# A change to a kernel

A Trainium2 kernel in raw Bass. Each change is traced through the code before it is run; then its result is given, and at the end why.

## The inputs

From the reference program:

~~~python
kernel_name = 'mk_flamingo_gated_d2_seqx_r4_37dd46'
~~~

The reference program's inputs, by name, type and shape:

~~~text
x: float32 [32, 256, 256]
ctx_1024: float32 [32, 256, 256]
g_xattn: float32 [2]
g_ffn: float32 [2]
L0_xattn_Wq: float32 [256, 256]
L0_xattn_bq: float32 [256]
L0_xattn_Wk: float32 [256, 256]
L0_xattn_bk: float32 [256]
L0_xattn_Wv: float32 [256, 256]
L0_xattn_bv: float32 [256]
L0_ffn_w1: float32 [1024, 256]
L0_ffn_b1: float32 [1024]
L0_ffn_w2: float32 [256, 1024]
L0_ffn_b2: float32 [256]
L1_ffn_gate_w: float32 [8, 256]
L1_ffn_lb_bias: float32 [8]
L1_ffn_w1: float32 [8, 256, 256]
L1_ffn_w2: float32 [8, 256, 256]
L1_ffn_cfc: float32 [256, 256]
L1_ffn_cproj: float32 [256, 256]
~~~

## The kernel

This version passes the check below. Parts that the changes do not touch are left out, as marked.

~~~python
from contextlib import ExitStack
import numpy as np
import concourse.bass as bass
from concourse import mybir
from concourse.alu_op_type import AluOpType as ALU
ACT = mybir.ActivationFunctionType
AX = mybir.AxisListType
F32 = mybir.dt.float32
BF16 = mybir.dt.bfloat16
P = 128
B, S, D = 32, 256, 256
PAIR = 2
STEPS = B // PAIR
TILES = PAIR * S // P
TOK = PAIR * S
F = 1024
H, DK = 16, 16
E = 8
EPS = 1e-5
MAGIC = 1.5 * 2.0 ** 23
LOGISTIC_R, LOGISTIC_STEPS = 3.9, 10
FILLS_A = (
    [("dft_ctx", m, "act") for m in range(2)]
    + [("dft_q", m, "act") for m in range(2)]
    + [("proj_q", 0, "dve"), ("proj_q", 1, "act")]
    + [("proj_kv", 0, "dve"), ("proj_kv", 1, "act"), ("proj_kv", 2, "dve"), ("proj_kv", 3, "act")]
    + [("inverse", c, "dve") for c in range(2)]
)
FILLS_B = (
# ... lines 30 to 39 left out
    + [("logits", 0, "dve")]
)
ORDER = [
    ("b", "centre"), ("e", "gates"), ("e", 0), ("e", 1), ("a", "stats"), ("e", 2), ("a", "ctx"),
    ("b", "int1"), ("a", "sig"), ("e", 3), ("b", "ffn1_0"), ("a", "logistic0"), ("b", "gelu0"), ("e", 4),
    ("b", "gelu1"), ("b", "ffn1_1"), ("a", "logistic1"), ("e", 5), ("b", "gelu2"), ("a", "logistic2"), ("e", 6),
    ("b", "gelu3"), ("a", "query"), ("b", "int2_cols"), ("a", "dft"), ("e", 7), ("b", "int2"), ("b", "ffn2"),
    ("a", "proj"), ("b", "qpad"), ("a", "ham00"), ("e", 8), ("b", "query_T"), ("a", "ham01"),
    ("b", "max0"), ("a", "ham02"), ("e", 9), ("b", "max1"), ("a", "ham03"), ("e", 10), ("b", "max2"),
    ("a", "ham04"), ("b", "max3"), ("a", "ham05"), ("e", 11), ("b", "max4"), ("a", "ham06"), ("b", "max5"),
    ("e", 12), ("b", "shift"), ("a", "ham07"), ("b", "exp0"), ("a", "ham10"), ("b", "exp1"), ("a", "ham11"),
    ("b", "exp2"), ("a", "ham12"), ("e", 13), ("b", "mix0"), ("a", "ham13"), ("e", 14), ("b", "mix1"),
    ("b", "exp3"), ("a", "ham14"), ("b", "exp4"), ("a", "ham15"), ("a", "ham16"), ("b", "exp5"), ("a", "ham17"),
    ("e", 15), ("b", "mix2"), ("e", 16), ("e", 17), ("b", "mix3"), ("a", "inverse"), ("b", "y"), ("e", 18),
    ("a", "values"), ("b", "moe"), ("e", 19), ("b", "logits"),
]
WOVEN = {13: (0, 0, 24), 14: (0, 24, 48), 15: (1, 0, 16), 16: (1, 16, 32), 17: (1, 32, 48)}
class Ring:
    def __init__(self, fills, banks, s_full, s_drained):
        self.fills, self.banks, self.s_full, self.s_drained = fills, banks, s_full, s_drained
        self.index = {f[:2]: j for j, f in enumerate(fills)}
        self.total = {e: sum(f[2] == e for f in fills) for e in s_drained}
    def bank(self, key):
        return self.banks[self.index[key] % len(self.banks)]
    def wait_full(self, eng, it, key):
        eng.wait_ge(self.s_full, it * len(self.fills) + self.index[key] + 1)
    def wait_drained(self, eng, it, key):
        j = self.index[key]
        e = self.fills[j][2]
        eng.wait_ge(self.s_drained[e], it * self.total[e] + sum(f[2] == e for f in self.fills[:j]) + 1)
    def wait_free(self, eng, it, key):
        n, banks = self.index[key], len(self.banks)
        bank, n = n % banks, n - 1
        while n % len(self.fills) % banks != bank:
            n -= 1
        if n >= 0:
            self.wait_drained(eng, it, self.fills[n][:2])
        elif not first(it):
            self.wait_drained(eng, it - 1, self.fills[n][:2])
def first(it):
    return isinstance(it, int) and it == 0
def attention_round(n):
    r, g = n // 4, n % 4
    return (g, [2 * r, 2 * r + 1], 256) if r < 2 else (g, [0, 1, 2, 3], 128)
def build(nc, x, ctx_in, ctx_t, gains, wq_t, wkv_t, bias_qkv, w1_t, b1, w2_t, b2, gate_t, lb,
# ... lines 85 to 89 left out
    with ExitStack() as stack:
        def sb(name, shape, dt=F32):
            return stack.enter_context(nc.sbuf_tensor(name, shape, dt))
        def sem(name):
            return stack.enter_context(nc.semaphore(name))
# ... lines 95 to 102 left out
        wkv_sb = sb("wkv_sb", [P, 2, 512])
        bias_sb = sb("bias_sb", [P, 3, 256])
# ... lines 105 to 109 left out
        lb_sb = sb("lb_sb", [P, E])
# ... lines 111 to 122 left out
        q_sb = sb("q_sb", [P, TILES, D])
# ... lines 124 to 133 left out
        spec_kv = sb("spec_kv", [P, 2, 2, 4, P])
# ... lines 135 to 138 left out
        dc_t = prod_sb[:, 0:1024].rearrange("p (m b k) -> p m b k", m=2, b=PAIR)
# ... lines 140 to 142 left out
        int2 = big[:, 4096:6144].bitcast(BF16).rearrange("p (t f) -> p t f", t=TILES)
# ... lines 144 to 151 left out
        int1 = q_t16[:, 0:2, :].rearrange("p c n -> p (c n)").rearrange("p (t d) -> p t d", t=TILES)
# ... lines 153 to 160 left out
        VE, RSTD = st_b[:, 0, :], st_b[:, 1, :]
        lg = sb("lg", [P, TILES, E])
        zb = sb("zb", [P, TILES, E])
# ... lines 164 to 167 left out
        def psum(name):
            return stack.enter_context(nc.psum_tensor(name, [P, 512], F32))
        A = Ring(FILLS_A, [psum(f"a{n}") for n in range(2)], sem("s_a_full"),
                 {"act": sem("s_a_drained_act"), "dve": sem("s_a_drained_dve")})
        Bb = Ring(FILLS_B, [psum(f"b{n}") for n in range(4)], sem("s_b_full"),
                  {"act": sem("s_b_drained_act"), "dve": sem("s_b_drained_dve")})
# ... lines 174 to 176 left out
        s_dve_a, s_dve_b, s_pool_a, s_pool_b = (sem(n) for n in ("s_dve_a", "s_dve_b", "s_pool_a", "s_pool_b"))
# ... lines 178 to 183 left out
        s_cols_a, s_cols_b = sem("s_cols_a"), sem("s_cols_b")
# ... lines 185 to 187 left out
        s_int1, s_int2 = sem("s_int1"), sem("s_int2")
# ... lines 189 to 191 left out
        s_y, s_gex, s_lg = (sem(n) for n in ("s_y", "s_gex", "s_lg"))
        s_up, s_relu, s_sq, s_down, s_acc = (sem(n) for n in ("s_up", "s_relu", "s_sq", "s_down", "s_acc"))
        N_CONST = 18
        ROUND = 2 * (E + 1)
        def before(it):
            return (it + 1) * ROUND
        def run(eng, stage_a, stage_b, expert, woven=None):
            def one(i, a=True, b=True, e=True):
                for kind, name in ORDER:
                    if kind == "a" and a:
                        stage_a(i, name)
                    if kind == "b" and b:
                        stage_b(i - 1, name)
                    if kind == "e" and woven and name in WOVEN:
                        woven(i, name, b, e)
                    elif kind == "e" and e:
                        expert(i - 2, name)
# ... lines 209 to 224 left out
            def load_rows(it):
                if not first(it):
                    A.wait_drained(sp, it - 1, ("inverse", 1))
                sp.dma_start(x_sb[:], x_v[:, bass.ds(it * TILES, TILES), :]).then_inc(s_x_in, 16)
                if not first(it):
                    A.wait_full(sp, it - 1, ("dft_ctx", 1))
                    sp.wait_ge(s_v1, it)
                sp.dma_start(ctx_sb[:], ctx_v[:, bass.ds(it * TILES, TILES), :]).then_inc(s_ctx_in, 16)
            def load_keys(it):
                if first(it):
                    sp.wait_ge(s_keys_set, 1)
                else:
                    Bb.wait_full(sp, it - 1, ("exp", 23))
                for g in range(4):
                    for b in range(PAIR):
                        sp.dma_start(k_t[32 * g:32 * g + DK, g % 2, :, b * S:(b + 1) * S],
                                     kt_v[g][:, :, bass.ds(it * PAIR + b, 1), :].rearrange("j c b t -> j c (b t)")
                                     ).then_inc(s_kt_in, 16)
            def store(it):
                sp.wait_ge(s_acc, before(it + 1))
                sp.dma_start(out_v[:, bass.ds(it * TILES, TILES), :], xacc[:]).then_inc(s_stored, 16)
# ... lines 246 to 260 left out
        def _(pe):
# ... lines 262 to 318 left out
            def pad_transposes(it, kind):
                for c in range(4):
                    Bb.wait_free(pe, it, (kind, c))
                    for t in range(TILES):
                        last = nc.tensor.transpose(Bb.bank((kind, c))[:, t * 128:(t + 1) * 128],
                                                   q_pad[:, t, 4 * c:4 * c + 4, :].rearrange("p h j -> p (h j)"),
                                                   ident_sb[:])
                    last.then_inc(Bb.s_full, 1)
            def transform(it, kind, rows):
                for m in range(2):
                    A.wait_free(pe, it, (kind, m))
                    for b in range(PAIR):
                        for t in range(2):
                            last = mm(A.bank((kind, m))[:, b * 256:(b + 1) * 256],
                                      rows[:, 2 * b + t, m * 128:(m + 1) * 128], dft_sb[:, t, :],
                                      start=t == 0, stop=t == 1)
                    last.then_inc(A.s_full, 1)
            def stage_a(it, name):
                if name == "ctx":
                    pe.wait_ge(s_ctx_in, 16 * it + 16)
                    transform(it, "dft_ctx", ctx_sb)
                elif name == "dft":
                    pe.wait_ge(s_qtok, it + 1)
                    transform(it, "dft_q", q_sb)
                elif name == "proj":
                    A.wait_drained(pe, it, ("dft_q", 1))
                    for kc in range(2):
                        A.wait_free(pe, it, ("proj_q", kc))
                        for b in range(PAIR):
                            for m in range(2):
                                last = mm(A.bank(("proj_q", kc))[:, b * 256:(b + 1) * 256],
                                          dq_t[:, m, b, kc * 128:(kc + 1) * 128], wq_sb[:, m, :],
                                          start=m == 0, stop=m == 1)
                        last.then_inc(A.s_full, 1)
                    for b in range(PAIR):
                        for kc in range(2):
                            key = ("proj_kv", 2 * b + kc)
                            A.wait_free(pe, it, key)
                            for m in range(2):
                                last = mm(A.bank(key)[:, :], dc_t[:, m, b, kc * 128:(kc + 1) * 128], wkv_sb[:, m, :],
                                          start=m == 0, stop=m == 1)
                            last.then_inc(A.s_full, 1)
                elif name == "inverse":
                    pe.wait_ge(s_ham, 2 * it + 2)
                    for c in range(2):
                        A.wait_free(pe, it, ("inverse", c))
                        for part in range(2):
                            last = mm(A.bank(("inverse", c))[:, :], idft_sb[:, part, c * 128:(c + 1) * 128],
                                      spec_q[:, 2 * part, :, :].rearrange("p c n -> p (c n)"),
                                      start=part == 0, stop=part == 1)
                        last.then_inc(A.s_full, 1)
            def stage_b(it, name):
                if name == "int1":
# ... lines 372 to 374 left out
                    for c in range(2):
                        for t in range(TILES):
                            last = nc.tensor.transpose(tp[:, c, t * 128:(t + 1) * 128],
                                                       int1[:, t, c * 128:(c + 1) * 128], ident16_sb[:])
                    last.then_inc(Bb.s_full, 1)
                elif name in ("ffn1_0", "ffn1_1"):
                    if name == "ffn1_0":
                        Bb.wait_drained(pe, it, ("int1_T", 0))
                    for t in (0, 1) if name == "ffn1_0" else (2, 3):
                        for f in range(2):
                            key = ("ffn1", 2 * t + f)
                            Bb.wait_free(pe, it, key)
                            for c in range(2):
                                last = mm(Bb.bank(key)[:, :], int1_t[:, c, t * 128:(t + 1) * 128],
                                          w1_q[:, c, f * 512:(f + 1) * 512], start=c == 0, stop=c == 1)
                            last.then_inc(Bb.s_full, 1)
                elif name == "int2":
                    for t in range(TILES):
                        pe.wait_ge(s_int2, it * TILES + t + 1)
                        Bb.wait_free(pe, it, ("int2_T", t))
                        tp = Bb.bank(("int2_T", t))[:, :].bitcast(BF16).rearrange("p (c n) -> p c n", c=8)
                        for c in range(8):
                            last = nc.tensor.transpose(tp[:, c, :], int2[:, t, c * 128:(c + 1) * 128], ident16_sb[:])
                        last.then_inc(Bb.s_full, 1)
                elif name == "ffn2":
                    for t in range(TILES):
                        key = ("ffn2", t // 2)
                        if t % 2 == 0:
                            Bb.wait_free(pe, it, key)
                        Bb.wait_drained(pe, it, ("int2_T", t))
                        for c in range(8):
                            last = mm(Bb.bank(key)[:, (t % 2) * 256:(t % 2 + 1) * 256],
                                      int2_t[:, c, t * 128:(t + 1) * 128], w2_q[:, c, :], start=c == 0, stop=c == 7)
                        if t % 2:
                            last.then_inc(Bb.s_full, 1)
                elif name == "query_T":
                    pe.wait_ge(s_qpad, it + 1)
# ... lines 412 to 441 left out
            def expert(it, k, between=lambda: None):
                if k == "gates":
                    return
                if k < ROUND:
                    if k == 0:
                        Bb.wait_drained(pe, it, ("moe_T", 1))
                    pe.wait_ge(s_relu, before(it) + k)
                    e, m = k // 2, k % 2
                    for c in range(2):
                        last = mm(up_ps[:, :], moe1_sb[:, c, e * 256 + m * 128:e * 256 + (m + 1) * 128],
                                  y_t[:, c, :], start=c == 0, stop=c == 1)
                        if c:
                            last.then_inc(s_up, 1)
                        between()
                if k >= 2:
                    p, half = (k - 2) // 2, k % 2
                    pe.wait_ge(s_sq, it * ROUND + 2 * p + 2)
                    pe.wait_ge(s_acc, before(it) + k - 2)
                    for t in (2 * half, 2 * half + 1):
                        for m in range(2):
                            last = mm(down_ps[:, (t % 2) * 256:(t % 2 + 1) * 256],
                                      relu_sb[:, p % 2, m, t * 128:(t + 1) * 128],
                                      moe2_sb[:, m, p * 256:(p + 1) * 256], start=m == 0, stop=m == 1)
                            if t % 2 and m:
                                last.then_inc(s_down, 1)
                            between()
            def woven(i, k, b, e):
                batch, at, past = WOVEN[k]
                if not e and b:
                    mix(i - 1, batch, at, past)
                elif not b:
                    expert(i - 2, k) if e else None
                else:
                    shares = [at + (past - at) * n // 6 for n in range(7)]
                    done = iter(zip(shares, shares[1:]))
                    expert(i - 2, k, lambda: mix(i - 1, batch, *next(done)))
            run(pe, stage_a, stage_b, expert, woven)
        @block.scalar
        def _(act):
            act.sem_inc(s_relu, ROUND)
            act.wait_ge(s_const, 16 * N_CONST)
            nc.scalar.activation(tgain[:], gains_sb[:], ACT.Tanh).then_inc(s_prep_act, 1)
            def drain(ring, it, key, out_ap, in_ap, scale=1.0, func=ACT.Copy):
                ring.wait_full(act, it, key)
                nc.scalar.activation(out_ap, in_ap, func, scale=scale).then_inc(ring.s_drained["act"], 1)
            def flat(ap):
                return ap.rearrange("p b k -> p (b k)")
            def stage_a(it, name):
                if name == "ctx":
                    if not first(it):
                        act.wait_ge(s_ham, 2 * it)
                    for m in range(2):
                        drain(A, it, ("dft_ctx", m), flat(dc_t[:, m]), A.bank(("dft_ctx", m))[:, :], scale=scale_mem)
                elif name == "sig":
                    act.wait_ge(s_cols_a, 2 * it + 1)
                    nc.scalar.activation(EXPN, NRM, ACT.Exp, scale=-float(np.sqrt(D))).then_inc(s_expn, 1)
                elif name == "dft":
                    for m in range(2):
                        drain(A, it, ("dft_q", m), flat(dq_t[:, m]), A.bank(("dft_q", m))[:, :])
                elif name == "proj":
                    drain(A, it, ("proj_q", 1), spec_q[:, 2, :, :].rearrange("p c (b n) -> p c b n", b=PAIR),
                          A.bank(("proj_q", 1))[:, :].rearrange("p (b c n) -> p c b n", b=PAIR, c=4))
                    for b in range(PAIR):
                        drain(A, it, ("proj_kv", 2 * b + 1),
                              spec_kv[:, 1, :, :, b * 64:(b + 1) * 64].rearrange("p v c n -> p (v c) n"),
                              A.bank(("proj_kv", 2 * b + 1))[:, :].rearrange("p (v n) -> p v n", n=64))
            def stage_b(it, name):
                if name == "int1":
                    drain(Bb, it, ("int1_T", 0), int1_t.rearrange("p c n -> p (c n)"),
                          Bb.bank(("int1_T", 0))[:, :].bitcast(BF16))
                elif name.startswith("gelu"):
                    t = int(name[4])
                    Bb.wait_drained(act, it, ("ffn1", 2 * t + 1))
                    nc.scalar.activation(hid[:, t, :], hid[:, t, :], ACT.Gelu).then_inc(s_gelu, 1)
                    act.wait_ge(s_gelu, it * TILES + t + 1)
                    nc.scalar.activation(int2[:, t, :], hid[:, t, :], ACT.Square,
                                         accum_out=SS[:, t:t + 1]).then_inc(s_square, 1)
                elif name == "int2":
                    for t in range(TILES):
                        drain(Bb, it, ("int2_T", t), int2_t[:, :, t * 128:(t + 1) * 128],
                              Bb.bank(("int2_T", t))[:, :].bitcast(BF16).rearrange("p (c n) -> p c n", c=8))
                elif name == "ffn2":
                    act.wait_ge(s_kt_in, 16 * 4 * PAIR * (it + 1))
                    if not first(it):
                        Bb.wait_full(act, it - 1, ("row_max", 23))
                    for par in range(2):
                        nc.scalar.activation(k_t16[:, par], k_t[:, par], ACT.Copy).then_inc(s_kt16, 1)
                elif name == "query_T":
                    for c in range(4):
                        drain(Bb, it, ("query_T", c), q_t16[:, c, :], Bb.bank(("query_T", c))[:, :])
                elif name == "shift":
                    for c in range(4):
                        drain(Bb, it, ("shifted_T", c), q_t[:, c, :], Bb.bank(("shifted_T", c))[:, :])
                elif name.startswith("exp"):
                    if name == "exp3":
                        Bb.wait_full(act, it, ("mix", 1))
                    for n in range(4 * int(name[3]), 4 * int(name[3]) + 4):
                        drain(Bb, it, ("exp", n), probs[:, n % 12, :], Bb.bank(("exp", n))[:, :], func=ACT.Exp)
                elif name == "moe":
                    for m in range(2):
                        drain(Bb, it, ("moe_T", m), y_t[:, m, :], Bb.bank(("moe_T", m))[:, :])
            def expert(it, k):
                if k == "gates":
                    act.wait_ge(s_lg, it + 1)
                    nc.scalar.activation(gex[:], lg[:], ACT.Exp, scale=-1.0).then_inc(s_gex, 1)
                    return
                if k >= ROUND:
                    return
                e, m = k // 2, k % 2
                act.wait_ge(s_down, before(it) + (2 * (e - 1) if e >= 2 else 0))
                act.wait_ge(s_up, it * ROUND + k + 1)
                nc.scalar.activation(relu_sb[:, e % 2, m, :], up_ps[:, :], ACT.Relu).then_inc(s_relu, 1)
            run(act, stage_a, stage_b, expert)
        @block.gpsimd
        def _(eng):
# ... lines 557 to 559 left out
                def wait_ge(s, value):
                    g.wait_ge(s, value)
                    if not isinstance(value, int):
                        g.sem_inc(s_rider, 1)
            class Chain:
                def __init__(self, s, n):
                    self.s, self.n, self.base, self.k = s, n, 0, 0
                def start(self, it):
                    self.base, self.k = it * self.n, 0
                def __call__(self, ins):
                    self.k += 1
                    ins.then_inc(self.s, 1)
                    pool.wait_ge(self.s, self.base + self.k)
            link_a, link_b = Chain(s_pool_a, counts["pool_a"]), Chain(s_pool_b, counts["pool_b"])
            g.memset(v1[:], 1.0)
# ... lines 575 to 585 left out
            def pw(o, i, which):
                return g.tensor_tensor(o, i, powers[:, which, :], ALU.pow)
            def quant_cols(mx, rr, k, sc, deq):
                link_b(g.tensor_tensor(CL, mx, rr, ALU.mult))
                link_b(g.tensor_scalar(CL, CL, 1e-5, None, ALU.max))
                g.tensor_scalar(sc, CL, deq[:, 0:1], None, ALU.mult)
                link_b(pw(INV, CL, 2))
                link_b(g.tensor_tensor(INV, INV, rr, ALU.mult))
                return g.tensor_scalar(k, INV, 127.0, None, ALU.mult)
            def row_zero(it, n):
                left = spec_q
                link_a(g.tensor_copy(left[:, 1], left[:, 0]))
                link_a(g.tensor_copy(left[0:1, 1], left[0:1, 2]))
                g.memset(left[0:1, 2], 0.0).then_inc(s_row0, 1)
            def stage_a(it, name):
                if name == "stats":
                    link_a.start(it)
                    pool.wait_ge(s_stats_a, it + 1)
                    link_a(g.tensor_scalar(VE_A, mv_a[:, :, 1], EPS, None, ALU.add))
                    pw(RSTD_A, VE_A, 0)
                    link_a(pw(SD, mv_a[:, :, 1], 1))
                    g.tensor_tensor(NRM, SD, RSTD_A, ALU.mult).then_inc(s_cols_a, 1)
                elif name.startswith("logistic"):
                    r = int(name[8:])
                    if r == 0:
                        pool.wait_ge(s_sig, it + 1)
                    for _ in range(4 * r, min(4 * r + 4, LOGISTIC_STEPS)):
                        g.tensor_scalar(OMS, SIG, -1.0, 1.0, ALU.mult, ALU.add)
                        link_a(g.tensor_scalar(RS, SIG, LOGISTIC_R, None, ALU.mult))
                        link_a(g.tensor_tensor(SIG, RS, OMS, ALU.mult))
                    if r == 2:
                        link_a(g.tensor_scalar(MOD, SIG, 0.1, 1.0 - 0.05, ALU.mult, ALU.add))
                        link_a(g.tensor_tensor(MOD, MOD, wave_sb[:, :], ALU.mult))
                        g.tensor_tensor(ROWS, MOD, RSTD_A, ALU.mult).then_inc(s_cols_a, 1)
                elif name == "proj":
                    A.wait_drained(pool, it, ("proj_q", 0))
                    A.wait_drained(pool, it, ("proj_q", 1))
                    row_zero(it, 0)
                elif name == "ham10":
                    pool.wait_ge(s_ham, 2 * it + 1)
                    row_zero(it, 1)
                elif name == "values":
                    if not first(it):
                        Bb.wait_full(pool, it - 1, ("mix", 3))
                    pool.wait_ge(s_ctx_in, 16 * it + 16)
                    g.tensor_copy(v1[:, :, :, 0:DK], ctx_sb[:, :, :].rearrange("p t (h j) -> p t h j", h=H)).then_inc(s_v1, 1)
                    counts["pool_a_seen"] = link_a.k
            def stage_b(it, name):
                if name == "centre":
                    link_b.start(it)
                    pool.wait_ge(s_stats_b, 4 * it + 1)
                    link_b(g.tensor_scalar(VE, mv_b[:, :, 1], EPS, None, ALU.add))
                    link_b(pw(RSTD, VE, 0))
                    link_b(g.tensor_tensor(MS, mv_b[:, :, 1], RSTD, ALU.mult))
                    link_b(g.tensor_tensor(MS, MS, RSTD, ALU.mult))
                    link_b(g.tensor_scalar(MS, MS, EPS, None, ALU.add))
                    link_b(pw(R1, MS, 0))
                    link_b(g.tensor_tensor(RR, R1, RSTD, ALU.mult))
                    quant_cols(MX, RR, K1, SC1, deq1).then_inc(s_cols_b, 1)
                elif name == "int2_cols":
                    pool.wait_ge(s_square, it * TILES + TILES)
                    link_b(g.tensor_scalar(MS, SS, 1.0 / F, EPS, ALU.mult, ALU.add))
                    link_b(pw(R1, MS, 0))
                    pool.wait_ge(s_stats_b, 4 * it + 2)
                    quant_cols(MX2, R1, K2, SC2, deq2).then_inc(s_cols_b, 1)
                elif name in ("qpad", "y"):
                    pool.wait_ge(s_stats_b, 4 * it + (3 if name == "qpad" else 4))
                    if name == "qpad":
                        if not first(it):
                            Bb.wait_full(pool, it - 1, ("shifted_T", 3))
                        g.memset(q_pad[:, :, :, DK:DK + 1], 0.0).then_inc(s_zero, 1)
                    link_b(g.tensor_scalar(VE, mv_b[:, :, 1], EPS, None, ALU.add))
                    pw(RSTD, VE, 0).then_inc(s_cols_b, 1)
                    if name == "y":
                        counts["pool_b_seen"] = link_b.k
            def expert(it, k):
                if k == "gates" or k >= ROUND:
                    return
                pool.wait_ge(s_relu, before(it) + k + 1)
                r = relu_sb[:, k // 2 % 2, k % 2, :]
                g.tensor_tensor(r, r, r, ALU.mult).then_inc(s_sq, 1)
            run(g, stage_a, stage_b, expert)
        @block.vector
        def _(dve):
            v = nc.vector
            n_prep = [0]
            def prep(ins):
                n_prep[0] += 1
                ins.then_inc(s_dve_a, 1)
                dve.wait_ge(s_dve_a, n_prep[0])
# ... lines 676 to 698 left out
            class Chain:
                def __init__(self, s, n, start):
                    self.s, self.n, self.offset, self.base, self.k = s, n, start, 0, 0
                def start(self, it):
                    self.base, self.k = self.offset + it * self.n, 0
                def __call__(self, ins):
                    self.k += 1
                    ins.then_inc(self.s, 1)
                    dve.wait_ge(self.s, self.base + self.k)
            link_a = Chain(s_dve_a, counts["dve_a"], n_prep[0])
            link_b = Chain(s_dve_b, counts["dve_b"], 0)
            link_gates = Chain(s_dve_gates, counts["dve_gates"], 0)
            def row_stats(src, bn, mv, link):
                for t in range(TILES):
                    last = v.bn_stats(bn[:, t, :], src[:, t, :])
                link(last)
                v.sem_inc(s_rider, 1)
                for t in range(TILES):
                    last = v.bn_aggr(mv[:, t, :], bn[:, t, :])
                return last
            def products(left, right):
                return (left.unsqueeze(2).broadcast_to([P, 4, 4, P]), right.unsqueeze(1).broadcast_to([P, 4, 4, P]))
            def hamilton(it, n, piece):
                right = spec_kv[:, :, n]
                T = prod[:, 0]
# ... lines 724 to 745 left out
            def stage_a(it, name):
                if name == "stats":
                    link_a.start(it)
                    dve.wait_ge(s_x_in, 16 * it + 16)
                    row_stats(x_sb, bn_a, mv_a, link_a).then_inc(s_stats_a, 1)
                elif name == "sig":
                    dve.wait_ge(s_expn, it + 1)
                    link_a(v.tensor_scalar(ONE_E, EXPN, 1.0, None, ALU.add))
                    v.reciprocal(SIG, ONE_E).then_inc(s_sig, 1)
                elif name == "query":
                    dve.wait_ge(s_stats_a, it + 1)
                    dve.wait_ge(s_cols_a, 2 * it + 2)
                    for t in range(TILES):
                        last = v.tensor_scalar(q_sb[:, t, :], x_sb[:, t, :], mv_a[:, t, 0:1], ROWS[:, t:t + 1],
                                               ALU.subtract, ALU.mult)
                    last.then_inc(s_qtok, 1)
                elif name == "proj":
                    A.wait_full(dve, it, ("proj_q", 0))
                    bq = bias_sb[:, 0, :].rearrange("p (c n) -> p c n", c=4).unsqueeze(2).broadcast_to([P, 4, PAIR, 64])
                    v.tensor_tensor(spec_q[:, 0].rearrange("p c (b n) -> p c b n", b=PAIR),
                                    A.bank(("proj_q", 0))[:, :].rearrange("p (b c n) -> p c b n", b=PAIR, c=4),
                                    bq, ALU.add).then_inc(A.s_drained["dve"], 1)
                    for b in range(PAIR):
                        A.wait_full(dve, it, ("proj_kv", 2 * b))
                        v.tensor_tensor(
                            spec_kv[:, 0, :, :, b * 64:(b + 1) * 64].rearrange("p v c n -> p (v c) n"),
                            A.bank(("proj_kv", 2 * b))[:, :].rearrange("p (v n) -> p v n", n=64),
                            bias_sb[:, 1:3, :].rearrange("p v (c n) -> p (v c) n", n=64), ALU.add
                        ).then_inc(A.s_drained["dve"], 1)
                elif name.startswith("ham"):
                    n, piece = int(name[3]), int(name[4])
                    if (n, piece) == (0, 0):
                        A.wait_drained(dve, it, ("proj_kv", 2))
                        A.wait_drained(dve, it, ("proj_kv", 3))
                    hamilton(it, n, piece)
                elif name == "inverse":
                    for c in range(2):
                        A.wait_full(dve, it, ("inverse", c))
                        att = A.bank(("inverse", c))[:, :].rearrange("p (c b n) -> p c b n", c=4, b=PAIR)
                        for b in range(PAIR):
                            t = 2 * b + c
                            last = v.scalar_tensor_tensor(
                                x1_sb[:, t, :].rearrange("p (c n) -> p c n", c=4), att[:, :, b, :], tgain[:, 0:1],
                                x_sb[:, t, :].rearrange("p (c n) -> p c n", c=4), ALU.mult, ALU.add)
                        last.then_inc(A.s_drained["dve"], 1)
                    A.wait_drained(dve, it, ("inverse", 1))
                    counts["dve_a_seen"] = link_a.k
            def drained(ins):
                return ins.then_inc(Bb.s_drained["dve"], 1)
            def stage_b(it, name):
                if name == "centre":
# ... lines 797 to 799 left out
                        last = v.tensor_scalar(q_sb[:, t, :], x1_sb[:, t, :], mv_b[:, t, 0:1], None, ALU.subtract)
                    link_b(last)
                    v.tensor_reduce(MX, q_sb[:], AX.X, ALU.max, apply_absolute_value=True).then_inc(s_stats_b, 1)
                elif name == "int1":
                    dve.wait_ge(s_cols_b, 4 * it + 1)
                    for t in range(TILES):
                        last = v.tensor_scalar(q_sb[:, t, :], q_sb[:, t, :], K1[:, t:t + 1], MAGIC, ALU.mult, ALU.add)
                    link_b(last)
                    v.tensor_scalar(int1, q_sb[:], MAGIC, None, ALU.subtract).then_inc(s_int1, 1)
                elif name in ("ffn1_0", "ffn1_1"):
                    for t in (0, 1) if name == "ffn1_0" else (2, 3):
# ... lines 811 to 858 left out
                elif name.startswith("mix"):
# ... lines 860 to 868 left out
                    if n == TILES - 1:
                        row_stats(xw, bn_b, mv_b, link_b).then_inc(s_stats_b, 1)
                elif name == "y":
                    dve.wait_ge(s_stats_b, 4 * it + 4)
# ... lines 873 to 875 left out
                                               ALU.subtract, ALU.mult)
                    last.then_inc(s_y, 1)
                    counts["dve_b_seen"] = link_b.k
            def gates(it):
                link_gates.start(it)
                Bb.wait_full(dve, it, ("logits", 0))
                drained(v.tensor_copy(lg[:], Bb.bank(("logits", 0))[:, 0:TILES * E].rearrange("p (t e) -> p t e", e=E)))
                Bb.wait_drained(dve, it, ("logits", 0))
                v.tensor_tensor(zb[:], lg[:], lb_sb[:].unsqueeze(1).broadcast_to([P, TILES, E]), ALU.add).then_inc(s_lg, 1)
                dve.wait_ge(s_lg, it + 1)
                zj = zb[:].unsqueeze(2).broadcast_to([P, TILES, E, E])
                ze = zb[:].unsqueeze(3).broadcast_to([P, TILES, E, E])
                v.tensor_tensor(cmp_gt, zj, ze, ALU.is_gt)
                link_gates(v.tensor_tensor(cmp_eq, zj, ze, ALU.is_equal))
                tie_b = tie_sb[:].rearrange("p e j -> p (e j)").unsqueeze(1).broadcast_to([P, TILES, E * E])
                eq = cmp_eq.rearrange("p t e j -> p t (e j)")
                link_gates(v.tensor_tensor(eq, eq, tie_b, ALU.mult))
                link_gates(v.tensor_tensor(cmp_gt, cmp_gt, cmp_eq, ALU.add))
                link_gates(v.tensor_reduce(rank[:], cmp_gt, AX.X, ALU.add))
                dve.wait_ge(s_gex, it + 1)
                link_gates(v.tensor_scalar(gex[:], gex[:], 1.0, None, ALU.add))
                link_gates(v.reciprocal(gex[:], gex[:]))
                link_gates(v.scalar_tensor_tensor(gate[:], rank[:], 1.5, gex[:], ALU.is_lt, ALU.mult))
                link_gates(v.tensor_reduce(gsum[:], gate[:], AX.X, ALU.add))
                link_gates(v.tensor_scalar(gsum[:], gsum[:], 1e-6, None, ALU.add))
                link_gates(v.reciprocal(gsum[:], gsum[:]))
                link_gates(v.tensor_scalar(gsum[:], gsum[:], tgain[:, 3:4], None, ALU.mult))
                link_gates(v.tensor_tensor(gate[:], gate[:], gsum[:].unsqueeze(2).broadcast_to([P, TILES, E]), ALU.mult))
                counts["dve_gates_seen"] = link_gates.k
            def expert(it, k):
                if k == "gates":
                    gates(it)
                    return
                if k < 2:
                    return
                p, half = (k - 2) // 2, k % 2
                if p == 0:
                    dve.wait_ge(s_stored, 16 * (it + 1))
                else:
                    dve.wait_ge(s_acc, before(it) + 2 * (p - 1) + half + 1)
                dve.wait_ge(s_down, before(it) + k - 1)
                for t in (2 * half, 2 * half + 1):
                    w = gate[:, t, p:p + 1] if p < E else tgain[:, 3:4]
                    last = v.scalar_tensor_tensor(xacc[:, t, :], down_ps[:, (t % 2) * 256:(t % 2 + 1) * 256], w,
                                                  (xw if p == 0 else xacc)[:, t, :], ALU.mult, ALU.add)
                last.then_inc(s_acc, 1)
# ... lines 922 to 936 left out
def _shape_constants():
# ... lines 938 to 942 left out
    wave = np.tile(wave.reshape(2, P).T, (1, PAIR)).astype(np.float32)
# ... lines 944 to 946 left out
    sig = lambda z: 1 / (1 + np.exp(-z))
    mem = sum(w * (0.9 * 0.5 + 0.1 * sig(z)) for w, z in ((0.4, 0.7), (0.3, 0.8), (0.3, 0.6)))
    tie = np.tile((np.arange(E)[None, :] < np.arange(E)[:, None]).astype(np.float32), (P, 1, 1)).reshape(P, E, E)
    return dict(dft=fwd.reshape(2, P, S).transpose(1, 0, 2), idft=back.transpose(1, 0, 2), wave=wave,
                masks=masks, ident=np.eye(P, dtype=np.float32), tie=tie), float(mem)
def kernel(**inp):
# ... lines 953 to 956 left out
    def rows(m):
        return m.reshape(-1, P, m.shape[-1]).transpose(1, 0, 2)
    def spread(vec):
        return np.broadcast_to(vec, (P, vec.size))
# ... lines 961 to 975 left out
    for name, arr in arrays.items():
        arr = np.ascontiguousarray(arr)
        feeds[f"in_{name}"] = arr
        aps[name] = nc.dram_tensor(f"in_{name}", arr.shape, mybir.dt.from_np(arr.dtype), kind="ExternalInput").ap()
    out = nc.dram_tensor("out_x", (B, S, D), F32, kind="ExternalOutput").ap()
    counts = {"dve_a": 16, "dve_b": 19, "dve_gates": 12, "pool_a": 28, "pool_b": 19}
# ... lines 982 to 986 left out
~~~

## The check

Each version is built for the chip and then run in the instruction-level simulator with its race detector on. The run must end, and the outputs must be finite and agree with the reference within bounds. A version can fail by a data race, a semaphore race, a deadlock, NaN or inf, wrong values, a read of memory that it has not written, or a refusal by the build. The simulator fills memory that was never written with NaN and refuses most reads of bytes that still belong to an earlier tile.

## Change 1, to the kernel above

~~~diff
--- before.py
+++ after.py
@@ -20,9 +20,9 @@
 MAGIC = 1.5 * 2.0 ** 23
 LOGISTIC_R, LOGISTIC_STEPS = 3.9, 10
 FILLS_A = (
-    [("dft_ctx", m, "act") for m in range(2)]
-    + [("dft_q", m, "act") for m in range(2)]
+    [("dft_q", m, "act") for m in range(2)]
     + [("proj_q", 0, "dve"), ("proj_q", 1, "act")]
+    + [("dft_ctx", m, "act") for m in range(2)]
     + [("proj_kv", 0, "dve"), ("proj_kv", 1, "act"), ("proj_kv", 2, "dve"), ("proj_kv", 3, "act")]
     + [("inverse", c, "dve") for c in range(2)]
 )
@@ -40,18 +40,19 @@
     + [("logits", 0, "dve")]
 )
 ORDER = [
-    ("b", "centre"), ("e", "gates"), ("e", 0), ("e", 1), ("a", "stats"), ("e", 2), ("a", "ctx"),
-    ("b", "int1"), ("a", "sig"), ("e", 3), ("b", "ffn1_0"), ("a", "logistic0"), ("b", "gelu0"), ("e", 4),
-    ("b", "gelu1"), ("b", "ffn1_1"), ("a", "logistic1"), ("e", 5), ("b", "gelu2"), ("a", "logistic2"), ("e", 6),
-    ("b", "gelu3"), ("a", "query"), ("b", "int2_cols"), ("a", "dft"), ("e", 7), ("b", "int2"), ("b", "ffn2"),
-    ("a", "proj"), ("b", "qpad"), ("a", "ham00"), ("e", 8), ("b", "query_T"), ("a", "ham01"),
-    ("b", "max0"), ("a", "ham02"), ("e", 9), ("b", "max1"), ("a", "ham03"), ("e", 10), ("b", "max2"),
-    ("a", "ham04"), ("b", "max3"), ("a", "ham05"), ("e", 11), ("b", "max4"), ("a", "ham06"), ("b", "max5"),
-    ("e", 12), ("b", "shift"), ("a", "ham07"), ("b", "exp0"), ("a", "ham10"), ("b", "exp1"), ("a", "ham11"),
-    ("b", "exp2"), ("a", "ham12"), ("e", 13), ("b", "mix0"), ("a", "ham13"), ("e", 14), ("b", "mix1"),
-    ("b", "exp3"), ("a", "ham14"), ("b", "exp4"), ("a", "ham15"), ("a", "ham16"), ("b", "exp5"), ("a", "ham17"),
-    ("e", 15), ("b", "mix2"), ("e", 16), ("e", 17), ("b", "mix3"), ("a", "inverse"), ("b", "y"), ("e", 18),
-    ("a", "values"), ("b", "moe"), ("e", 19), ("b", "logits"),
+    ("e", "gates"), ("e", 0), ("e", 1), ("a", "stats"), ("e", 2), ("b", "int1"), ("a", "sig"), ("e", 3),
+    ("b", "ffn1_0"), ("a", "logistic0"), ("b", "gelu0"), ("e", 4), ("b", "gelu1"), ("b", "ffn1_1"),
+    ("a", "logistic1"), ("e", 5), ("b", "gelu2"), ("a", "logistic2"), ("e", 6), ("a", "query"), ("b", "gelu3"),
+    ("b", "int2_cols"), ("e", 7), ("a", "dft"), ("b", "int2"), ("b", "int2_T0"), ("e", 8), ("b", "int2_T1"),
+    ("b", "ffn2"), ("a", "proj_q"), ("b", "qpad"), ("a", "row0"), ("a", "ctx"), ("b", "query_T"),
+    ("b", "max0"), ("e", 9), ("b", "max1"), ("e", 10), ("b", "max2"), ("a", "proj_kv0"),
+    ("b", "max3"), ("e", 11), ("b", "max4"), ("a", "proj_kv1"), ("b", "max5"), ("e", 12), ("b", "shift"),
+    ("b", "exp0"), ("a", "ham00"), ("a", "ham01"), ("b", "exp1"), ("a", "ham02"), ("a", "ham03"),
+    ("b", "exp2"), ("a", "ham04"), ("e", 13), ("b", "mix0"), ("a", "ham05"), ("a", "ham06"),
+    ("e", 14), ("b", "mix1"), ("a", "ham07"), ("a", "ham10"), ("b", "exp3"), ("a", "ham11"), ("a", "ham12"),
+    ("b", "exp4"), ("a", "ham13"), ("a", "ham14"), ("b", "exp5"), ("a", "ham15"), ("a", "ham16"),
+    ("e", 15), ("b", "mix2"), ("a", "ham17"), ("e", 16), ("e", 17), ("b", "mix3"), ("b", "y"), ("a", "inverse"),
+    ("e", 18), ("a", "values"), ("b", "moe"), ("next b", "centre"), ("e", 19), ("b", "logits"),
 ]
 WOVEN = {13: (0, 0, 24), 14: (0, 24, 48), 15: (1, 0, 16), 16: (1, 16, 32), 17: (1, 32, 48)}
 class Ring:
@@ -202,6 +203,8 @@
                         stage_a(i, name)
                     if kind == "b" and b:
                         stage_b(i - 1, name)
+                    if kind == "next b" and a:
+                        stage_b(i, name)
                     if kind == "e" and woven and name in WOVEN:
                         woven(i, name, b, e)
                     elif kind == "e" and e:
@@ -340,7 +343,7 @@
                 elif name == "dft":
                     pe.wait_ge(s_qtok, it + 1)
                     transform(it, "dft_q", q_sb)
-                elif name == "proj":
+                elif name == "proj_q":
                     A.wait_drained(pe, it, ("dft_q", 1))
                     for kc in range(2):
                         A.wait_free(pe, it, ("proj_q", kc))
@@ -350,14 +353,16 @@
                                           dq_t[:, m, b, kc * 128:(kc + 1) * 128], wq_sb[:, m, :],
                                           start=m == 0, stop=m == 1)
                         last.then_inc(A.s_full, 1)
-                    for b in range(PAIR):
-                        for kc in range(2):
-                            key = ("proj_kv", 2 * b + kc)
-                            A.wait_free(pe, it, key)
-                            for m in range(2):
-                                last = mm(A.bank(key)[:, :], dc_t[:, m, b, kc * 128:(kc + 1) * 128], wkv_sb[:, m, :],
-                                          start=m == 0, stop=m == 1)
-                            last.then_inc(A.s_full, 1)
+                elif name in ("proj_kv0", "proj_kv1"):
+                    b = int(name[7])
+                    A.wait_drained(pe, it, ("dft_ctx", 1))
+                    for kc in range(2):
+                        key = ("proj_kv", 2 * b + kc)
+                        A.wait_free(pe, it, key)
+                        for m in range(2):
+                            last = mm(A.bank(key)[:, :], dc_t[:, m, b, kc * 128:(kc + 1) * 128], wkv_sb[:, m, :],
+                                      start=m == 0, stop=m == 1)
+                        last.then_inc(A.s_full, 1)
                 elif name == "inverse":
                     pe.wait_ge(s_ham, 2 * it + 2)
                     for c in range(2):
@@ -388,8 +393,8 @@
                                 last = mm(Bb.bank(key)[:, :], int1_t[:, c, t * 128:(t + 1) * 128],
                                           w1_q[:, c, f * 512:(f + 1) * 512], start=c == 0, stop=c == 1)
                             last.then_inc(Bb.s_full, 1)
-                elif name == "int2":
-                    for t in range(TILES):
+                elif name in ("int2_T0", "int2_T1"):
+                    for t in (0, 1) if name == "int2_T0" else (2, 3):
                         pe.wait_ge(s_int2, it * TILES + t + 1)
                         Bb.wait_free(pe, it, ("int2_T", t))
                         tp = Bb.bank(("int2_T", t))[:, :].bitcast(BF16).rearrange("p (c n) -> p c n", c=8)
@@ -498,13 +503,14 @@
                 elif name == "dft":
                     for m in range(2):
                         drain(A, it, ("dft_q", m), flat(dq_t[:, m]), A.bank(("dft_q", m))[:, :])
-                elif name == "proj":
+                elif name == "proj_q":
                     drain(A, it, ("proj_q", 1), spec_q[:, 2, :, :].rearrange("p c (b n) -> p c b n", b=PAIR),
                           A.bank(("proj_q", 1))[:, :].rearrange("p (b c n) -> p c b n", b=PAIR, c=4))
-                    for b in range(PAIR):
-                        drain(A, it, ("proj_kv", 2 * b + 1),
-                              spec_kv[:, 1, :, :, b * 64:(b + 1) * 64].rearrange("p v c n -> p (v c) n"),
-                              A.bank(("proj_kv", 2 * b + 1))[:, :].rearrange("p (v n) -> p v n", n=64))
+                elif name in ("proj_kv0", "proj_kv1"):
+                    b = int(name[7])
+                    drain(A, it, ("proj_kv", 2 * b + 1),
+                          spec_kv[:, 1, :, :, b * 64:(b + 1) * 64].rearrange("p v c n -> p (v c) n"),
+                          A.bank(("proj_kv", 2 * b + 1))[:, :].rearrange("p (v n) -> p v n", n=64))
             def stage_b(it, name):
                 if name == "int1":
                     drain(Bb, it, ("int1_T", 0), int1_t.rearrange("p c n -> p (c n)"),
@@ -516,8 +522,8 @@
                     act.wait_ge(s_gelu, it * TILES + t + 1)
                     nc.scalar.activation(int2[:, t, :], hid[:, t, :], ACT.Square,
                                          accum_out=SS[:, t:t + 1]).then_inc(s_square, 1)
-                elif name == "int2":
-                    for t in range(TILES):
+                elif name in ("int2_T0", "int2_T1"):
+                    for t in (0, 1) if name == "int2_T0" else (2, 3):
                         drain(Bb, it, ("int2_T", t), int2_t[:, :, t * 128:(t + 1) * 128],
                               Bb.bank(("int2_T", t))[:, :].bitcast(BF16).rearrange("p (c n) -> p c n", c=8))
                 elif name == "ffn2":
@@ -540,12 +546,11 @@
                 elif name == "moe":
                     for m in range(2):
                         drain(Bb, it, ("moe_T", m), y_t[:, m, :], Bb.bank(("moe_T", m))[:, :])
-            def expert(it, k):
-                if k == "gates":
+                elif name == "logits":
                     act.wait_ge(s_lg, it + 1)
                     nc.scalar.activation(gex[:], lg[:], ACT.Exp, scale=-1.0).then_inc(s_gex, 1)
-                    return
-                if k >= ROUND:
+            def expert(it, k):
+                if k == "gates" or k >= ROUND:
                     return
                 e, m = k // 2, k % 2
                 act.wait_ge(s_down, before(it) + (2 * (e - 1) if e >= 2 else 0))
@@ -617,7 +622,7 @@
                         link_a(g.tensor_scalar(MOD, SIG, 0.1, 1.0 - 0.05, ALU.mult, ALU.add))
                         link_a(g.tensor_tensor(MOD, MOD, wave_sb[:, :], ALU.mult))
                         g.tensor_tensor(ROWS, MOD, RSTD_A, ALU.mult).then_inc(s_cols_a, 1)
-                elif name == "proj":
+                elif name == "row0":
                     A.wait_drained(pool, it, ("proj_q", 0))
                     A.wait_drained(pool, it, ("proj_q", 1))
                     row_zero(it, 0)
@@ -759,19 +764,20 @@
                         last = v.tensor_scalar(q_sb[:, t, :], x_sb[:, t, :], mv_a[:, t, 0:1], ROWS[:, t:t + 1],
                                                ALU.subtract, ALU.mult)
                     last.then_inc(s_qtok, 1)
-                elif name == "proj":
+                elif name == "proj_q":
                     A.wait_full(dve, it, ("proj_q", 0))
                     bq = bias_sb[:, 0, :].rearrange("p (c n) -> p c n", c=4).unsqueeze(2).broadcast_to([P, 4, PAIR, 64])
                     v.tensor_tensor(spec_q[:, 0].rearrange("p c (b n) -> p c b n", b=PAIR),
                                     A.bank(("proj_q", 0))[:, :].rearrange("p (b c n) -> p c b n", b=PAIR, c=4),
                                     bq, ALU.add).then_inc(A.s_drained["dve"], 1)
-                    for b in range(PAIR):
-                        A.wait_full(dve, it, ("proj_kv", 2 * b))
-                        v.tensor_tensor(
-                            spec_kv[:, 0, :, :, b * 64:(b + 1) * 64].rearrange("p v c n -> p (v c) n"),
-                            A.bank(("proj_kv", 2 * b))[:, :].rearrange("p (v n) -> p v n", n=64),
-                            bias_sb[:, 1:3, :].rearrange("p v (c n) -> p (v c) n", n=64), ALU.add
-                        ).then_inc(A.s_drained["dve"], 1)
+                elif name in ("proj_kv0", "proj_kv1"):
+                    b = int(name[7])
+                    A.wait_full(dve, it, ("proj_kv", 2 * b))
+                    v.tensor_tensor(
+                        spec_kv[:, 0, :, :, b * 64:(b + 1) * 64].rearrange("p v c n -> p (v c) n"),
+                        A.bank(("proj_kv", 2 * b))[:, :].rearrange("p (v n) -> p v n", n=64),
+                        bias_sb[:, 1:3, :].rearrange("p v (c n) -> p (v c) n", n=64), ALU.add
+                    ).then_inc(A.s_drained["dve"], 1)
                 elif name.startswith("ham"):
                     n, piece = int(name[3]), int(name[4])
                     if (n, piece) == (0, 0):
@@ -876,12 +882,13 @@
                                                ALU.subtract, ALU.mult)
                     last.then_inc(s_y, 1)
                     counts["dve_b_seen"] = link_b.k
+                elif name == "logits":
+                    Bb.wait_full(dve, it, ("logits", 0))
+                    drained(v.tensor_copy(lg[:], Bb.bank(("logits", 0))[:, 0:TILES * E].rearrange("p (t e) -> p t e", e=E)))
+                    Bb.wait_drained(dve, it, ("logits", 0))
+                    v.tensor_tensor(zb[:], lg[:], lb_sb[:].unsqueeze(1).broadcast_to([P, TILES, E]), ALU.add).then_inc(s_lg, 1)
             def gates(it):
                 link_gates.start(it)
-                Bb.wait_full(dve, it, ("logits", 0))
-                drained(v.tensor_copy(lg[:], Bb.bank(("logits", 0))[:, 0:TILES * E].rearrange("p (t e) -> p t e", e=E)))
-                Bb.wait_drained(dve, it, ("logits", 0))
-                v.tensor_tensor(zb[:], lg[:], lb_sb[:].unsqueeze(1).broadcast_to([P, TILES, E]), ALU.add).then_inc(s_lg, 1)
                 dve.wait_ge(s_lg, it + 1)
                 zj = zb[:].unsqueeze(2).broadcast_to([P, TILES, E, E])
                 ze = zb[:].unsqueeze(3).broadcast_to([P, TILES, E, E])
~~~

### Trace

1. Hunks in the diff's order.
 - `FILLS_A`: `dft_ctx` moves behind `dft_q` and `proj_q`; the `A.s_full` counts and ACT's `A.s_drained` counts are renumbered.
 - `ORDER`: "ctx" moves after "proj_q", "proj" splits into `proj_q`, `row0`, `proj_kv0`, `proj_kv1`, the PE/ACT part of "int2" becomes `int2_T0/1`, the hamiltons move later, and "centre" goes from the head of a step to its tail as `("next b", "centre")`.
 - `run`: a "next b" entry calls `stage_b(i, name)` when `a` holds.
 - PE: `proj_q`, `proj_kv0/1` with an added wait on `dft_ctx` 1; `int2_T0/1`.
 - ACT: the same splits; the `gex` Exp moves from expert "gates" to `stage_b` "logits".
 - Pool: `row_zero(it, 0)` runs at "row0".
 - DVE: the same splits; the `lg` copy and the `zb` add move from `gates` to "logits".

2. Ring A numbering. The new list is dft_q0, dft_q1, proj_q0, proj_q1, dft_ctx0, dft_ctx1, kv0..kv3, inverse0, inverse1: 12 fills on 2 banks. PE visits dft, proj_q, ctx, proj_kv0, proj_kv1, inverse, the same order. ACT drains dft_q0, dft_q1, proj_q1, ctx0, ctx1, kv1, kv3 (7). DVE drains proj_q0, kv0, kv2, inverse0, inverse1 (5). Each engine's issue order matches the list, so `wait_full` and `wait_drained` values are right. For dft_ctx0 (index 4, bank 0), `wait_free` steps back to index 2, proj_q0, a DVE drain already issued by then.

3. `dc_t` shares bytes with `prod_sb`. Could hamilton overwrite it too early? ACT writes it after `act.wait_ge(s_ham, 2 * it)`. PE reads it after `A.wait_drained(pe, it, ("dft_ctx", 1))`. DVE starts ham00 only after kv2 and kv3 are drained, hence after PE's last read. This closes. `row0` waits for both proj_q drains and ham00 comes later; hamilton's own wait on `s_row0` is in a left-out part.

4. Gates. In step i, `stage_b(i - 1, "logits")` writes `lg`, `zb` and increments `s_lg` to (i-1)+1. In step i+1, `gates(i-1)` waits `s_lg >= it + 1` and later `s_gex >= it + 1`. ACT's "logits" waits for the same `s_lg`. The former `gates` emitted the same pair of DVE instructions without `link_gates`, so the 12 links counted for `dve_gates` are unchanged. Closes.

5. Int2 split: PE and ACT still run int2_T 0, 1, 2, 3 before ffn2, as `ffn2` needs through `Bb.wait_drained(pe, it, ("int2_T", t))`. DVE's "int2" body is left out but keeps its name.

6. `q_sb` with the moved centre. Step i: query(i) writes, dft(i) reads, then centre(i) writes at the tail. DVE has waited for proj_q0 full by then, which PE reaches after dft. Step i+1: int1(i) reads `q_sb` before query(i+1). This closes for those users. The destination of "y" is in left-out lines, so whether moe still reads `q_sb` under the centre cannot be settled.

7. Stats order: pool and DVE do y(i-1) (`s_stats_b >= 4*(i-1)+4`), then centre(i) (`4*i+1`). The sequence per pair is kept, and centre(i) on pool rewrites `VE`/`RSTD` only after DVE's MX reduce, which follows DVE's y. Values hold.

8. The chains. Pool's centre does `link_b.start(it)`, setting `self.base, self.k = it * self.n, 0`; every later link waits `pool.wait_ge(self.s, self.base + self.k)`. In the old order one step held centre, int2_cols, qpad and y of the same pair, all from one `start`. Now centre(i) is emitted at the tail of step i, while int2_cols(i), qpad(i) and y(i) are emitted in step i+1. Is `base` still right when step i+1 is another trip of a runtime loop?

9. Is there a runtime loop? The end of `run` is left out. The printed code has `isinstance(it, int) and it == 0`, `bass.ds(it * TILES, TILES)` and `if not isinstance(value, int):` in pool's wait. These make sense only if `it` is sometimes a register expression, so early and late steps are plain integers and the middle steps are one traced body.

10. Values, taking for illustration integer steps 0 and 1 and a body from i=2. Pool links per pair: centre 7 + 4 = 11, int2_cols 2 + 4 = 6, qpad 1, y 1: 19 = `counts["pool_b"]`.
 - Step 0: centre(0), base 0, k ends at 11. Step 1: int2_cols(0) waits 12..17, correct; its tail centre(1) sets base 19, k=11.
 - Body, traced once: int2_cols(i-1) comes before the body's own centre, so its waits are the integers 19+12 .. 19+17 = 31..36, then 37 and 38 for qpad and y. Only the tail centre sets base to i*19.
 - Trip i=2 (pair 1): 31..38 are right.
 - Trip i=3 (pair 2): the right values are 50..57, but the emitted waits are still 31..38. After centre(2) the semaphore is at 38+11 = 49, so every wait passes at once.
 - A middle trip, i=8: needed 145.., waited 31..; again no wait.
 Starting the body elsewhere, or tracing several steps in it, changes the numbers but leaves the first step after the back edge with a constant base.

11. What is lost on pool: `link_b(g.tensor_scalar(MS, SS, ...))`, then `link_b(pw(R1, MS, 0))` reading `MS`, then the `CL` and `INV` chain. Each wait was the only thing between a write and the next instruction's read. The Trainium skill says a Pool instruction's completion gates only those who wait on its semaphore and does not hold back the next one; its stale reads are across cores, and these columns stay in their own partitions, so pool alone is the weaker case.

12. DVE has the same class, with `self.base = self.offset + it * self.n`. Its `start` call is not printed; lines 797 to 799 at the head of centre are left out, but centre is the first b stage and no other printed b stage calls it. In int1, `link_b(last)` stands between the write of `q_sb` and `v.tensor_scalar(int1, q_sb[:], MAGIC, ...)`. With a stale base that read has no effective wait. The Trainium skill states for VectorE that the pipeline drain does not make a same-engine read-after-write safe without a semaphore. Unordered accesses to `q_sb` follow.

13. The end of the run: the last pair's int1 and int2_cols come in a step with `a` false, so no centre precedes them, and their base would be the expression left from the body, used past the loop. That may be refused, or give a wrong number and a hang; the printed lines do not say. A reading past the last value would hang only after the stale trips.

14. Weighing: rings, gates, `dc_t` and the splits close. The chain base does not survive moving centre over the loop's back edge: from the second trip the links wait for values long passed, and writes and reads of `q_sb`, `MS`, `CL`, `INV` lose their order. The forecast is a data race, with a build refusal or a hang from the leftover loop expression as lesser possibilities.

Verdict before the run: it fails with a data race (chance of passing: 6 in 100).

### Result

The version failed with a data race.

~~~text
RaceCondition: Single-core race (core 0)
READ(q_sb) without proper synchronization with prior op WRITE(q_sb) which is DVE instruction #519, but this READ is only synchronized with DVE instructions through #512.
Prior Instruction I-4604 : DVE TensorScalarPtr wait:S[s_cols_b]>=R[DVE_tmp_4601] out=[dt.float32@q_sb_set:[[1024, 128], [1, 256]]] in=[dt.float32@q_sb_set:[[1024, 128], [1, 256]], dt.float32@st_set+64:[[96, 128], [1, 1]], 12582912] op0=AluOpType.mult reverse0=False op1=AluOpType.add reverse1=False apply_transpose=False is_tensor_scalar_addr=False is_scalar_tensor_tensor=False is_tensor_tensor_scan=False negate_second_output=False 
Current Instruction I-4609 : DVE TensorScalarPtr wait:S[s_dve_b]>=23 out=[dt.bfloat16@q_t16_set:[[2048, 128], [1, 1024]]] in=[dt.float32@q_sb_set:[[1024, 128], [1, 1024]], 12582912] op0=AluOpType.subtract reverse0=False op1=AluOpType.bypass reverse1=False apply_transpose=False is_tensor_scalar_addr=False is_scalar_tensor_tensor=False is_tensor_tensor_scan=False negate_second_output=False  update:S[s_int1]++1
~~~

## Trying a fix

Steps 8 and 12 found it: I-4609, the `int1` read of `q_sb`, waits for the constant `s_dve_b` >= 23, which a link of an earlier trip already met; the read is synchronized with DVE only through #512, while the write I-4604 is #519. The base must follow `it` in every `stage_b`, on DVE and Pool, with `k` kept.

~~~diff
--- before.py
+++ after.py
@@ -637,4 +637,5 @@
                     counts["pool_a_seen"] = link_a.k
             def stage_b(it, name):
+                link_b.base = it * link_b.n
                 if name == "centre":
                     link_b.start(it)
@@ -800,4 +801,5 @@
                 return ins.then_inc(Bb.s_drained["dve"], 1)
             def stage_b(it, name):
+                link_b.base = link_b.offset + it * link_b.n
                 if name == "centre":
                     link_b.start(it)
~~~

Each b stage now derives its base from its own pair, while `k` carries over from `centre`; Pool still counts 11 + 6 + 1 + 1 = 19. No `link_b` call of the old pair follows the next `centre` in printed code, so the counts hold, also after the loop. The risk is a second race behind this one, over bytes shared in left-out lines once `centre`, `dft_ctx` and the hamiltons moved. A pass is more likely than not. Chance of passing: 70 in 100.

The patched version passed the check.

The run reported no race on either chain once `base` follows `it`; the patched version was not run on a chip. The patch cures the fault and keeps the moved "centre" and every split. It gives up nothing of the change and adds no wait; it corrects the counts waited for. The DVE and Pool lines were tested together, so the Pool line is not proven alone.

## Why change 1 failed

The deciding rule comes from the code and the message: a wait traced once in a loop body, on a count that grows with every trip and is not reset, must wait for a value that grows with the trips too, as one computed from the loop variable does, and a Python integer set before the body stays a constant in it. Before the change, centre ran first among the b stages of its own step and set the base there.

The VectorE skill page says that the drain after an instruction does not make a same-engine read-after-write safe. Its measured cases read a `[P, 1]` statistic or a just-written tail, whereas this read begins with columns of `q_sb` that earlier instructions wrote, so harm to this pair on a chip is unclear; not run.

The trace in hindsight. The forecast was right. Step 10 decided it, on Pool, and step 12 carried it to the pair in the message. Pool's 11 + 6 + 1 + 1 = 19 links, 31..38 against 50..57, and 145 for pair 7 recount correctly. Step 9 inferred the runtime loop and step 12 inferred DVE's `start` in centre from left-out lines; the register wait beside the constant 23 bears out the first, and the fix's diff prints `link_b.start(it)` in DVE's centre. With the offset of 0 that `Chain(s_dve_b, counts["dve_b"], 0)` gives, 23 = 19 + 4 fits a body from i=2, though the 4 includes links of centre in left-out lines. Step 11's Pool hazard was not reported, and the patched version sets that chain's base too. Step 13's leftover base after the loop was not run by itself; the patched version sets it again in each b stage. Step 6's doubt about "y" stayed on unseen lines, and no race over it was reported in the passing run.

To carry over. When a stage moves across the back edge of a traced loop, check each build-time counter or base it sets: later stages traced before it in the body keep a constant from the step before the loop.
